# A change to a kernel

A Trainium2 kernel in raw Bass. Each change is traced through the code before it is run; then its result is given, and at the end why.

## The inputs

From the reference program:

~~~python
kernel_name = 'mk_adj_resnorm_d2_adj_r2_864c64'
~~~

The reference program's inputs, by name, type and shape:

~~~text
x: float32 [16, 512, 128]
adj: float32 [16, 512, 512]
L1_gnn_w_se: float32 [3, 128]
L1_gnn_b_se: float32 [3]
L1_gnn_conv1_w: float32 [128, 128, 1]
L1_gnn_bn1_g: float32 [128]
L1_gnn_bn1_b: float32 [128]
L1_gnn_bn1_m: float32 [128]
L1_gnn_bn1_v: float32 [128]
L1_gnn_conv2_w: float32 [128, 128, 17]
L1_gnn_bn2_g: float32 [128]
L1_gnn_bn2_b: float32 [128]
L1_gnn_bn2_m: float32 [128]
L1_gnn_bn2_v: float32 [128]
L1_gnn_w_msg: float32 [128, 128]
L1_gnn_b_msg: float32 [128]
L1_gnn_w_ih: float32 [384, 256]
L1_gnn_b_ih: float32 [384]
L1_gnn_w_hh: float32 [384, 128]
L1_gnn_b_hh: float32 [384]
~~~

## The kernel

This version passes the check below. Parts that the changes do not touch are left out, as marked.

~~~python
from contextlib import ExitStack
import numpy as np
import concourse.bass as bass
from concourse import mybir
F32 = mybir.dt.float32
F32R = mybir.dt.float32r
ALU = mybir.AluOpType
ACT = mybir.ActivationFunctionType
AX = mybir.AxisListType
B, N, D = 16, 512, 128
T = N // 128
SE = 3
TAPS = 17
PAD = TAPS // 2
HT = (TAPS + 1) // 2
HALF = N // 2
HW = HALF + PAD
EPS = 1e-5
MIN_NORM = 1e-15
MAX_NORM = 1.0 - 0.004
ARTANH_MAX = float(np.float32(1 - 1e-07))
SERIES_BELOW = 0.25
SERIES = [1.0 / (2 * k + 1) for k in range(8)]
(V_G1, V_B1, V_M1, V_V1, V_G2, V_B2, V_M2, V_V2, V_IR, V_IZ, V_IN, V_HR, V_HZ, V_HN, V_SE) = range(15)
N_VEC = 15
(C_MU, C_NU, C_AA, C_BA, C_CA, C_AB, C_BB, C_CB) = range(8)
(W_SC1, W_BI1, W_SC2, W_BI2, W_HR, W_HZ, W_N, W_HHN, W_NU, W_T1, W_T2, W_T3, W_T4) = range(13)
# ... lines 28 to 42 left out
def build(nc, x, adj_t, w_conv2, w_gru, w_small, vectors, b_msg, rows_const, ident_in, out):
    with ExitStack() as ctx:
        def sem(name):
            return ctx.enter_context(nc.semaphore(name))
        def sb(name, shape, dt=F32, where=ctx):
            return where.enter_context(nc.sbuf_tensor(name, shape, dt))
        def psum(name):
            return ctx.enter_context(nc.psum_tensor(name, [128, 512], F32))
# ... lines 51 to 53 left out
        bank_x = psum("bank_x")
# ... lines 55 to 57 left out
        adj_sb = [sb(f"adj_sb{i}", [128, T, N]) for i in range(2)]
# ... lines 59 to 69 left out
        der = sb("der", [128, 13])
# ... lines 71 to 85 left out
        y1 = sb("y1", [128, T, 128])
        st1 = sb("st1", [128, T, 6])
        mv1 = sb("mv1", [128, 3, T])
        ve1 = sb("ve1", [128, T])
        rstd1 = sb("rstd1", [128, T])
        x1_rows = [sb(f"x1_rows{i}", [128, T, 128]) for i in range(2)]
# ... lines 92 to 94 left out
        h = sb("h", [128, 3, HW])
        h_hi = sb("h_hi", [128, 3, HW], F32R)
        h_lo = sb("h_lo", [128, 3, HW], F32R)
        x1_bias = sb("x1_bias", [128, N])
        sm = [sb(f"sm{i}", [128, B * T]) for i in range(8)]
        pow_half = sb("pow_half", [128, B * T])
        nbias2 = sb("nbias2", [128, T])
        prep = ExitStack()
        EARLY = 2
        CHUNKS = [(2, 6), (6, 11), (11, B)]
        x_all = [sb(f"x_all{c}", [128, (b1 - b0) * T, 128], where=prep) for c, (b0, b1) in enumerate(CHUNKS)]
        x_sq = [sb(f"x_sq{i}", [128, T, 128], where=prep) for i in range(EARLY)]
        w2_st = sb("w2_st", [128, TAPS, 128], where=prep)
# ... lines 108 to 119 left out
        q_hi = sb("q_hi", [128, N], F32R)
# ... lines 121 to 137 left out
        y2 = sb("y2", [128, T, 128])
        st2 = sb("st2", [128, T, 6])
        mv2 = sb("mv2", [128, 3, T])
        ve2 = sb("ve2", [128, T])
        rstd2 = sb("rstd2", [128, T])
        y_out = [sb(f"y_out{i}", [128, T, 128]) for i in range(2)]
        names = """prep_x0 prep_x1 prep_x2 prep_rows prep_ident prep_bmsg prep_w2 prep_gru prep_small prep_vec adj_in0 adj_in1
            x_in0 x_in1 stored0 stored1
            sq_early sq_done ssum_early ssum_done ss_ready small_step root_done ln_done ln_ready art_done pool_const pad_done
            vec_step vec_eps vec_pow vec_done filt_done filt_split conv_hi_done gru_hi_done small_lo_done conv_lo_done gru_lo_done
            xt_done xt_hi_done xt_lo_done adj_hi_done adj_lo_done pow_ns pow_v1 pow_v2 xd_done
            conv1_done se_done msg_mm ghn_mm conv_p1 conv2_done dist_mm supp_mm srow_mm out_mm nmp_mm
            r_mm z_mm n_mm x1t_mm
            tr_done tz_done h_done smix_done small_hi_done nn_done msg_hi_done ghn_done tatb_done exp_done
            supp_out ss_done th_done xc_hi_done nm_hi_done x1t_out
            un_done npre_done hhi_done hlo_done hsum_done shi_done slo_done q_done qhi_done da_done dadb_done
            msgv_done msglo_done gate_done o_done am_done amhi_done amlo_done norm_done rnorm_done fac_done
            y1_done st1_done mv1_done ve1_done x1_done cz_done cv_done xc_lo_done
            y2_done st2_done mv2_done ve2_done nb2_done out_done nm_lo_done x1t_lo_done""".split()
        S = {n: sem(n) for n in names}
        def at(b, per, k):
            return b * per + k
        xr_dram = x.rearrange("b (t p) d -> b p t d", p=128)
        adj_dram = adj_t.rearrange("b (t p) i -> b p t i", p=128)
        out_dram = out.rearrange("b (t p) d -> b p t d", p=128)
        def row_of(dram, b):
            return dram[b] if isinstance(b, int) else dram[bass.ds(b, 1)].rearrange("a p t d -> (a p) t d")
        def cast_r(ap):
            return ap
        block = ctx.enter_context(nc.Block())
        @block.sync
        def _(sp):
            def load_x(b, par):
                sp.dma_start(x_rows[par][:], row_of(xr_dram, b)).then_inc(S[f"x_in{par}"], 16)
            def load_adj(b, par):
                sp.dma_start(adj_sb[par][:], row_of(adj_dram, b)).then_inc(S[f"adj_in{par}"], 16)
            def load(n, par):
                sp.wait_ge(S["y1_done"], at(n - 2, T, T))
                load_x(n, par)
                sp.wait_ge(S["am_done"], at(n - 2, T, T))
                sp.wait_ge(S["adj_lo_done"], at(n - 2, T, T))
                load_adj(n, par)
            def store(b, par):
                sp.wait_ge(S["out_done"], at(b, T, T))
                sp.dma_start(row_of(out_dram, b), y_out[par][:]).then_inc(S[f"stored{par}"], 16)
            sp.dma_start(vec[:], vectors).then_inc(S["prep_vec"], 16)
            sp.dma_start(rows[:], rows_const).then_inc(S["prep_rows"], 16)
            load_x(0, 0)
            load_x(1, 1)
            load_adj(0, 0)
            sp.dma_start(small_st[:], w_small).then_inc(S["prep_small"], 16)
            sp.dma_start(w2_st[:], w_conv2).then_inc(S["prep_w2"], 16)
            sp.dma_start(ident[:], ident_in).then_inc(S["prep_ident"], 16)
            sp.dma_start(gru_st[:], w_gru).then_inc(S["prep_gru"], 16)
            sp.dma_start(bmsg[:], b_msg.rearrange("(a c d) -> a c d", a=1, c=1).to_broadcast([128, T, 128])
                         ).then_inc(S["prep_bmsg"], 16)
            for c, (b0, b1) in enumerate(CHUNKS):
                sp.dma_start(x_all[c][:], x[b0:b1].rearrange("b (t p) d -> p (b t) d", p=128)
# ... lines 196 to 209 left out
        def _(pool):
# ... lines 211 to 216 left out
            def roots(part, b0, b1):
                pool.wait_ge(S["ss_ready"], part)
                c = slice(b0 * T, b1 * T)
                pool.tensor_tensor(sm[1][:, c], sm[0][:, c], pow_half[:, c], ALU.pow).then_inc(S["root_done"], 1)
            def xt_split(n, par, turn):
                pool.wait_ge(S[f"x_in{par}"], turn)
                if isinstance(n, int):
                    pool.wait_ge(S["art_done"], 1 if n < EARLY else 2)
                if not (isinstance(n, int) and n == 0):
                    pool.wait_ge(S["supp_mm"], n)
                a = art[:, n * T:(n + 1) * T] if isinstance(n, int) else art[:, bass.ds(n * T, T)]
                a_all = a.unsqueeze(2).to_broadcast([128, T, 128])
                pool.tensor_tensor(xt[:], x_rows[par][:], a_all, ALU.mult).then_inc(S["xt_done"], 1)
                pool.tensor_tensor(xt_hi[:], x_rows[par][:], a_all, ALU.mult).then_inc(S["xt_hi_done"], 1)
                pool.wait_ge(S["xt_done"], n + 1)
                pool.wait_ge(S["xt_hi_done"], n + 1)
                pool.tensor_tensor(xt_lo[:], xt[:], xt_hi[:].bitcast(F32), ALU.subtract).then_inc(S["xt_lo_done"], 1)
            def adj_low(n, par):
                for t in range(T):
                    pool.wait_ge(S["adj_hi_done"], at(n, T, t + 1))
                    pool.tensor_tensor(adj_lo[:, t, :], adj_sb[par][:, t, :], adj_hi[:, t, :].bitcast(F32),
                                       ALU.subtract).then_inc(S["adj_lo_done"], 1)
            def front_pows(n):
                pool.wait_ge(S["ss_done"], at(n, T, T))
                pool.tensor_tensor(norm0[:], ss[:], pow_half[:, 0:T], ALU.pow).then_inc(S["pow_ns"], 1)
                pool.wait_ge(S["ve1_done"], n + 1)
                pool.tensor_tensor(rstd1[:], ve1[:], neg_half_pow[:], ALU.pow).then_inc(S["pow_v1"], 1)
            def tail_xd(t, par):
                pool.wait_ge(S["nn_done"], t + 1)
                pool.tensor_tensor(xd[:], x1t[par][:], nn[:], ALU.subtract).then_inc(S["xd_done"], 1)
            def tail_pow(t):
                pool.wait_ge(S["ve2_done"], t + 1)
                pool.tensor_tensor(rstd2[:], ve2[:], neg_half_pow[:], ALU.pow).then_inc(S["pow_v2"], 1)
            def step(b, par, first=False, front=True, ahead=None):
                n, t = b + 1, b - 1
                if not first:
                    tail_xd(t, 1 - par)
                if front:
                    front_pows(n)
                if ahead is not None:
                    xt_split(b + 2, par, ahead)
                if not first:
                    tail_pow(t)
                if ahead is not None:
                    adj_low(b + 2, par)
            roots(1, 0, EARLY)
            adj_low(0, 0)
            xt_split(0, 0, 16)
            front_pows(0)
            xt_split(1, 1, 16)
            adj_low(1, 1)
            roots(2, EARLY, B)
            step(0, 0, first=True, ahead=32)
            with pool.Fori(1, B - 3, 2) as b:
                step(b, 1, ahead=8 * b + 24)
# ... lines 272 to 278 left out
        def _(act):
            act.wait_ge(S["x_in0"], 16)
            act.activation(x_sq[0][:], x_rows[0][:], ACT.Square).then_inc(S["sq_early"], 1)
            act.wait_ge(S["x_in1"], 16)
            act.activation(x_sq[1][:], x_rows[1][:], ACT.Square).then_inc(S["sq_early"], 1)
            def logs(part, b0, b1):
                act.wait_ge(S["ln_ready"], part)
                c = slice(b0 * T, b1 * T)
                act.activation(sm[5][:, c], sm[4][:, c], ACT.Ln).then_inc(S["ln_done"], 1)
            def adj_high(n, par, turn):
                act.wait_ge(S[f"adj_in{par}"], turn)
                if not (isinstance(n, int) and n == 0):
                    act.wait_ge(S["supp_mm"], n)
                for t in range(T):
                    act.activation(adj_hi[:, t, :], adj_sb[par][:, t, :], ACT.Copy).then_inc(S["adj_hi_done"], 1)
            def front_support(n):
                act.wait_ge(S["supp_mm"], n + 1)
                act.activation(supp[:], bank_p[:], ACT.Copy).then_inc(S["supp_out"], 1)
            def front_squares(n):
                act.wait_ge(S["srow_mm"], n + 1)
                for t in range(T):
                    act.activation(supp_sq[:, t, :], bank_x[:, t * 128:(t + 1) * 128], ACT.Square,
                                   accum_out=ss[:, t:t + 1]).then_inc(S["ss_done"], 1)
            def front_tanh(n):
                act.wait_ge(S["norm_done"], n + 1)
                act.activation(th[:], norm[:], ACT.Tanh).then_inc(S["th_done"], 1)
            def front_x1t(n, par):
                act.wait_ge(S["x1t_mm"], n + 1)
                act.activation(x1t_hi[par][:], bank_x[:], ACT.Copy)
                act.activation(x1t[par][:], bank_x[:], ACT.Copy).then_inc(S["x1t_out"], 1)
                act.activation(x1_bias[:], bank_x[:], ACT.Identity, bias=der[:, W_BI2:W_BI2 + 1]
                               ).then_inc(S["x1t_out"], 1)
            def tail_rz(t):
                act.wait_ge(S["r_mm"], t + 1)
                act.activation(tr[:], bank_a[0][:], ACT.Tanh, bias=der[:, W_HR:W_HR + 1], scale=0.5
                               ).then_inc(S["tr_done"], 1)
                act.wait_ge(S["z_mm"], t + 1)
                act.activation(tz[:], bank_a[1][:], ACT.Tanh, bias=der[:, W_HZ:W_HZ + 1], scale=0.5
                               ).then_inc(S["tz_done"], 1)
            def tail_n(t):
                act.wait_ge(S["npre_done"], t + 1)
                act.activation(nn[:], un[:], ACT.Tanh, bias=vec[:, V_IN:V_IN + 1]).then_inc(S["nn_done"], 1)
            def main_h(b):
                act.wait_ge(S["conv1_done"], b + 1)
                act.activation(h[:, 0:2, PAD // 2:PAD // 2 + HALF], bank_x[:].rearrange("p (m g) -> p g m", g=2),
                               ACT.Relu, bias=der[:, W_BI1:W_BI1 + 1], scale=der[:, W_SC1:W_SC1 + 1]
                               ).then_inc(S["h_done"], 1)
            def main_mix(b):
                act.wait_ge(S["se_done"], b + 1)
                act.activation(s_mix[:], bank_y[:], ACT.Identity, bias=der[:, W_NU:W_NU + 1],
                               scale=rows[:, C_MU:C_MU + 1]).then_inc(S["smix_done"], 1)
            def main_ghn(b):
                act.wait_ge(S["ghn_mm"], b + 1)
                act.activation(ghn[:], bank_v[:], ACT.Identity, bias=der[:, W_HHN:W_HHN + 1], scale=0.5
                               ).then_inc(S["ghn_done"], 1)
            def main_msg(b):
                act.wait_ge(S["msgv_done"], b + 1)
                act.activation(msg_hi[:], msg[:], ACT.Relu).then_inc(S["msg_hi_done"], 1)
            def main_tab(b):
                act.wait_ge(S["q_done"], b + 1)
                act.activation(ta[:], q[:], ACT.Identity, bias=rows[:, C_BA:C_BA + 1], scale=rows[:, C_AA:C_AA + 1]
                               ).then_inc(S["tatb_done"], 1)
                act.activation(tb[:], q[:], ACT.Identity, bias=rows[:, C_BB:C_BB + 1], scale=rows[:, C_AB:C_AB + 1]
                               ).then_inc(S["tatb_done"], 1)
            def main_exp(b, t):
                act.wait_ge(S["dist_mm"], at(b, T, t + 1))
                act.activation(e[:, t, :], bank_a[t % 2][:], ACT.Exp, scale=2.0).then_inc(S["exp_done"], 1)
            def main_amhi(b, t):
                act.wait_ge(S["am_done"], at(b, T, t + 1))
                act.activation(am_hi[:, t, :], e[:, t, :], ACT.Copy).then_inc(S["amhi_done"], 1)
            def main_conv_hi(b):
                act.wait_ge(S["cv_done"], b + 1)
                act.activation(xc_hi[:], cv[:], ACT.Relu).then_inc(S["xc_hi_done"], 1)
            def main_nm_hi(b):
                act.wait_ge(S["nmp_mm"], b + 1)
                act.activation(nm_hi[:], bank_y[:], ACT.Copy).then_inc(S["nm_hi_done"], 1)
            def tail_out(t, par, stored):
                act.wait_ge(S["nb2_done"], t + 1)
                if stored is not None:
                    act.wait_ge(S[f"stored{par}"], stored)
                for k in range(T):
                    act.activation(y_out[par][:, k, :], y2[:, k, :], ACT.Identity, bias=nbias2[:, k:k + 1],
                                   scale=rstd2[:, k:k + 1]).then_inc(S["out_done"], 1)
            def step(b, par, first=False, front=True, ahead=None, stored=None):
                n, t = b + 1, b - 1
                if not first:
                    tail_rz(t)
                main_h(b)
                main_mix(b)
                if not first:
                    tail_n(t)
                main_tab(b)
                main_msg(b)
                main_ghn(b)
                if front:
                    front_support(n)
                main_exp(b, 0)
                main_exp(b, 1)
                if front:
                    front_squares(n)
                main_amhi(b, 0)
                main_amhi(b, 1)
                main_exp(b, 2)
                main_exp(b, 3)
                if front:
                    front_tanh(n)
                main_amhi(b, 2)
                main_amhi(b, 3)
                if first:
                    logs(2, EARLY, B)
                main_conv_hi(b)
                main_nm_hi(b)
                if front:
                    front_x1t(n, 1 - par)
                if ahead is not None:
                    adj_high(b + 2, par, ahead)
                if not first:
                    tail_out(t, 1 - par, stored)
            logs(1, 0, EARLY)
            adj_high(0, 0, 16)
            act.wait_ge(S["prep_small"], 16)
            act.activation(small_hi[:], small_st[:], ACT.Copy).then_inc(S["small_hi_done"], 1)
            act.wait_ge(S["filt_split"], 1)
            act.activation(conv_hi[:, 1:3, :, :], filt[:], ACT.Copy).then_inc(S["conv_hi_done"], 1)
            act.activation(conv_hi[:, 0, :, :], w2_st[:, 0:TAPS:2, :], ACT.Copy).then_inc(S["conv_hi_done"], 1)
            act.wait_ge(S["prep_gru"], 16)
            act.activation(gru_hi[:], gru_st[:], ACT.Copy).then_inc(S["gru_hi_done"], 1)
            for c in range(len(CHUNKS)):
                act.wait_ge(S[f"prep_x{c}"], 16)
                act.activation(x_all[c][:], x_all[c][:], ACT.Square).then_inc(S["sq_done"], 1)
                if c == 0:
                    front_support(0)
                    front_squares(0)
                    front_tanh(0)
            act.wait_ge(S["vec_done"], 1)
            front_x1t(0, 0)
            adj_high(1, 1, 16)
            step(0, 0, first=True, ahead=32)
            step(1, 1, ahead=32)
            step(2, 0, ahead=48)
            with act.Fori(3, B - 3, 2) as b:
                step(b, 1, ahead=8 * b + 24, stored=8 * b - 8)
                step(b + 1, 0, ahead=8 * b + 40, stored=8 * b - 8)
            step(B - 3, 1, ahead=16 * (B // 2), stored=8 * (B - 3) - 8)
            step(B - 2, 0, stored=8 * (B - 3) - 8)
            step(B - 1, 1, front=False, stored=8 * (B - 1) - 8)
            tail_rz(B - 1)
            tail_n(B - 1)
            tail_out(B - 1, 1, 8 * (B - 1) - 8)
        @block.vector
        def _(dve):
            steps = [0]
            def small(ins):
                steps[0] += 1
                ins.then_inc(S["small_step"], 1)
                dve.wait_ge(S["small_step"], steps[0])
            for buf in (h, h_hi, h_lo):
                v = buf[:] if buf is h else buf[:].bitcast(F32)
                dve.memset(v[:, :, 0:PAD // 2], 0.0)
                dve.memset(v[:, :, PAD // 2 + HALF:HW], 0.0).then_inc(S["pad_done"], 1)
            dve.wait_ge(S["prep_vec"], 16)
            dve.wait_ge(S["prep_rows"], 16)
            dve.tensor_scalar(der[:, W_T1:W_T1 + 1], vec[:, V_V1:V_V1 + 1], EPS, None, ALU.add).then_inc(S["vec_eps"], 1)
            dve.tensor_scalar(der[:, W_T2:W_T2 + 1], vec[:, V_V2:V_V2 + 1], EPS, None, ALU.add).then_inc(S["vec_eps"], 1)
            def roots_in(part, b0, b1):
                c = slice(b0 * T, b1 * T)
                dve.tensor_scalar(sm[0][:, c], sm[0][:, c], MIN_NORM * MIN_NORM, None, ALU.max
                                  ).then_inc(S["ss_ready"], 1)
# ... lines 447 to 463 left out
            def art_out(part, b0, b1):
                c = slice(b0 * T, b1 * T)
                dve.wait_ge(S["ln_done"], part)
                small(dve.scalar_tensor_tensor(sm[5][:, c], sm[5][:, c], 0.5, sm[2][:, c], ALU.mult, ALU.mult))
                small(dve.tensor_tensor(sm[6][:, c], sm[6][:, c], sm[5][:, c], ALU.subtract))
                small(dve.tensor_tensor(sm[6][:, c], sm[6][:, c], sm[7][:, c], ALU.mult))
                dve.tensor_tensor(art[:, c], sm[5][:, c], sm[6][:, c], ALU.add).then_inc(S["art_done"], 1)
# ... lines 471 to 502 left out
            def front_factor(n):
                dve.wait_ge(S["pow_ns"], n + 1)
                dve.tensor_scalar(norm[:], norm0[:], MIN_NORM, None, ALU.max).then_inc(S["norm_done"], 1)
                dve.wait_ge(S["norm_done"], n + 1)
                dve.reciprocal(rnorm[:], norm[:]).then_inc(S["rnorm_done"], 1)
                dve.wait_ge(S["rnorm_done"], n + 1)
                dve.wait_ge(S["th_done"], n + 1)
                dve.scalar_tensor_tensor(fac[:], th[:], MAX_NORM, rnorm[:], ALU.min, ALU.mult).then_inc(S["fac_done"], 1)
            def front_y1(n, par):
                dve.wait_ge(S["fac_done"], n + 1)
                for t in range(T):
                    dve.scalar_tensor_tensor(y1[:, t, :], bank_x[:, t * 128:(t + 1) * 128], fac[:, t:t + 1],
                                             x_rows[par][:, t, :], ALU.mult, ALU.add).then_inc(S["y1_done"], 1)
            def stats(y, st, mv, ve, b, y_sem, y_per, st_sem, mv_sem, ve_sem):
                for t in range(T):
                    dve.wait_ge(S[y_sem], at(b, y_per, min(t + 1, y_per)))
                    dve.bn_stats(st[:, t, :], y[:, t, :]).then_inc(S[st_sem], 1)
                dve.wait_ge(S[st_sem], at(b, T, T))
                dve.tensor_tensor(mv[:, 0, :], st[:, :, 1], st[:, :, 4], ALU.add)
                dve.tensor_tensor(mv[:, 1, :], st[:, :, 1], st[:, :, 4], ALU.subtract)
                dve.tensor_tensor(mv[:, 2, :], st[:, :, 2], st[:, :, 5], ALU.add).then_inc(S[mv_sem], 1)
                dve.wait_ge(S[mv_sem], at(b, 2, 1))
                dve.tensor_scalar(mv[:, 0, :], mv[:, 0, :], 0.5, None, ALU.mult)
                dve.scalar_tensor_tensor(mv[:, 1, :], mv[:, 1, :], 0.25, mv[:, 1, :], ALU.mult, ALU.mult)
                dve.tensor_scalar(mv[:, 2, :], mv[:, 2, :], 1.0 / D, EPS, ALU.mult, ALU.add).then_inc(S[mv_sem], 1)
                dve.wait_ge(S[mv_sem], at(b, 2, 2))
                dve.tensor_tensor(ve[:], mv[:, 1, :], mv[:, 2, :], ALU.add).then_inc(S[ve_sem], 1)
            def front_x1(n, par):
                if not (isinstance(n, int) and n < 2):
                    dve.wait_ge(S["y2_done"], n - 1)
                dve.wait_ge(S["pow_v1"], n + 1)
                for t in range(T):
                    dve.tensor_scalar(x1_rows[par][:, t, :], y1[:, t, :], mv1[:, 0, t:t + 1], rstd1[:, t:t + 1],
                                      ALU.subtract, ALU.mult).then_inc(S["x1_done"], 1)
            def front_x1lo(n, par):
                dve.wait_ge(S["x1t_out"], at(n, 2, 1))
                dve.tensor_tensor(x1t_lo[par][:], x1t[par][:], x1t_hi[par][:].bitcast(F32), ALU.subtract
                                  ).then_inc(S["x1t_lo_done"], 1)
            def tail_un(t):
                dve.wait_ge(S["tr_done"], t + 1)
                dve.wait_ge(S["ghn_done"], t + 1)
                dve.scalar_tensor_tensor(un[:], tr[:], 1.0, ghn[:], ALU.add, ALU.mult).then_inc(S["un_done"], 1)
                dve.wait_ge(S["un_done"], t + 1)
                dve.wait_ge(S["n_mm"], t + 1)
                dve.tensor_tensor(un[:], bank_p[:], un[:], ALU.add).then_inc(S["npre_done"], 1)
            def tail_o(t):
                dve.wait_ge(S["xd_done"], t + 1)
                dve.wait_ge(S["tz_done"], t + 1)
                dve.scalar_tensor_tensor(xd[:], tz[:], 1.0, xd[:], ALU.add, ALU.mult).then_inc(S["gate_done"], 1)
                dve.wait_ge(S["gate_done"], t + 1)
                dve.scalar_tensor_tensor(o[:], xd[:], 0.5, nn[:], ALU.mult, ALU.add).then_inc(S["o_done"], 1)
            def tail_y2(t, par):
                dve.wait_ge(S["out_mm"], t + 1)
                dve.tensor_tensor(y2[:], bank_w[:].rearrange("p (t d) -> p t d", t=T), x1_rows[par][:], ALU.add
                                  ).then_inc(S["y2_done"], 1)
            def tail_stats(t):
                stats(y2, st2, mv2, ve2, t, "y2_done", 1, "st2_done", "mv2_done", "ve2_done")
            def tail_bias(t):
                dve.wait_ge(S["pow_v2"], t + 1)
                dve.scalar_tensor_tensor(nbias2[:], mv2[:, 0, :], -1.0, rstd2[:], ALU.mult, ALU.mult
                                         ).then_inc(S["nb2_done"], 1)
            def main_h(b):
                dve.wait_ge(S["h_done"], b + 1)
                dve.tensor_copy(h_hi[:, 0:2, :], h[:, 0:2, :]).then_inc(S["hhi_done"], 1)
                dve.wait_ge(S["hhi_done"], b + 1)
                dve.tensor_tensor(h_lo[:, 0:2, :], h[:, 0:2, :], h_hi[:, 0:2, :].bitcast(F32), ALU.subtract
                                  ).then_inc(S["hlo_done"], 1)
                dve.tensor_tensor(h[:, 2, :], h[:, 0, :], h[:, 1, :], ALU.add).then_inc(S["hsum_done"], 1)
                dve.wait_ge(S["hsum_done"], b + 1)
                dve.tensor_copy(h_hi[:, 2, :], h[:, 2, :]).then_inc(S["shi_done"], 1)
                dve.wait_ge(S["shi_done"], b + 1)
                dve.tensor_tensor(h_lo[:, 2, :], h[:, 2, :], h_hi[:, 2, :].bitcast(F32), ALU.subtract
                                  ).then_inc(S["slo_done"], 1)
            def main_q(b):
                dve.wait_ge(S["smix_done"], b + 1)
                dve.scalar_tensor_tensor(q[:], bank_y[:], vec[:, V_SE:V_SE + 1], s_mix[:], ALU.add, ALU.mult
                                         ).then_inc(S["q_done"], 1)
                dve.wait_ge(S["q_done"], b + 1)
                dve.tensor_copy(q_hi[:], q[:]).then_inc(S["qhi_done"], 1)
            def main_dab(b):
                dve.wait_ge(S["qhi_done"], b + 1)
                dve.wait_ge(S["tatb_done"], at(b, 2, 2))
                dve.scalar_tensor_tensor(da[:], q_hi[:].bitcast(F32), rows[:, C_CA:C_CA + 1], ta[:], ALU.mult, ALU.add
                                         ).then_inc(S["da_done"], 1)
                dve.scalar_tensor_tensor(db[:], q_hi[:].bitcast(F32), rows[:, C_CB:C_CB + 1], tb[:], ALU.mult, ALU.add
                                         ).then_inc(S["dadb_done"], 1)
            def main_msgv(b):
                if isinstance(b, int) and b == 0:
                    dve.wait_ge(S["prep_bmsg"], 16)
                dve.wait_ge(S["msg_mm"], b + 1)
                dve.tensor_tensor(msg[:], bank_w[:].rearrange("p (t d) -> p t d", t=T), bmsg[:], ALU.add
                                  ).then_inc(S["msgv_done"], 1)
            def main_msglo(b):
                dve.wait_ge(S["msg_hi_done"], b + 1)
                dve.scalar_tensor_tensor(msg_lo[:], msg[:], 0.0, msg_hi[:].bitcast(F32), ALU.max, ALU.subtract
                                         ).then_inc(S["msglo_done"], 1)
            def main_am(b, par, t):
                dve.wait_ge(S["exp_done"], at(b, T, t + 1))
                dve.tensor_tensor(e[:, t, :], e[:, t, :], adj_sb[par][:, t, :], ALU.mult).then_inc(S["am_done"], 1)
            def main_amlo(b, t):
                dve.wait_ge(S["amhi_done"], at(b, T, t + 1))
                dve.tensor_tensor(am_lo[:, t, :], e[:, t, :], am_hi[:, t, :].bitcast(F32), ALU.subtract
                                  ).then_inc(S["amlo_done"], 1)
# ... lines 606 to 618 left out
            def main_conv_lo(b):
                dve.wait_ge(S["xc_hi_done"], b + 1)
                dve.scalar_tensor_tensor(xc_lo[:], cv[:], 0.0, xc_hi[:].bitcast(F32), ALU.max, ALU.subtract
                                         ).then_inc(S["xc_lo_done"], 1)
            def main_nm_lo(b):
                dve.wait_ge(S["nm_hi_done"], b + 1)
                dve.tensor_tensor(nm_lo[:], bank_y[:], nm_hi[:].bitcast(F32), ALU.subtract).then_inc(S["nm_lo_done"], 1)
            def step(b, par, first=False, front=True):
                n, t = b + 1, b - 1
                if not first:
                    tail_un(t)
                main_h(b)
                main_q(b)
                main_msgv(b)
                main_dab(b)
                if not first:
                    tail_o(t)
                main_msglo(b)
                main_am(b, par, 0)
                main_am(b, par, 1)
                main_amlo(b, 0)
                if front:
                    front_factor(n)
                    front_y1(n, 1 - par)
                    stats(y1, st1, mv1, ve1, n, "y1_done", T, "st1_done", "mv1_done", "ve1_done")
                main_am(b, par, 2)
                main_am(b, par, 3)
                if not first:
                    tail_y2(t, 1 - par)
                main_amlo(b, 1)
                main_amlo(b, 2)
                if front:
                    front_x1(n, 1 - par)
                main_amlo(b, 3)
                if first:
                    dve.wait_ge(S["ssum_done"], len(CHUNKS))
                    art_out(2, EARLY, B)
                main_conv(b)
                main_conv_lo(b)
                if not first:
                    tail_stats(t)
                main_nm_lo(b)
                if front:
                    front_x1lo(n, 1 - par)
                if not first:
                    tail_bias(t)
            for c, (b0, b1) in enumerate(CHUNKS):
                dve.wait_ge(S["sq_done"], c + 1)
                dve.tensor_reduce(sm[0][:, b0 * T:b1 * T], x_all[c][:], AX.X, ALU.add).then_inc(S["ssum_done"], 1)
                if c == 0:
                    front_factor(0)
                    front_y1(0, 0)
                    stats(y1, st1, mv1, ve1, 0, "y1_done", T, "st1_done", "mv1_done", "ve1_done")
                    front_x1(0, 0)
            dve.wait_ge(S["ssum_done"], len(CHUNKS))
            roots_in(2, EARLY, B)
            front_x1lo(0, 0)
            dve.wait_ge(S["gru_hi_done"], 1)
            dve.tensor_tensor(gru_lo[:], gru_st[:], gru_hi[:].bitcast(F32), ALU.subtract).then_inc(S["gru_lo_done"], 1)
            log_in(2, EARLY, B)
            step(0, 0, first=True)
# ... lines 680 to 689 left out
        def _(pe):
            def passes(out_ap, w_hi, w_lo, v_hi, v_lo, start=True, stop=True):
                pe.matmul(out_ap, w_hi, v_hi, start=start, stop=False)
                pe.matmul(out_ap, w_lo, v_hi, start=False, stop=False)
                return pe.matmul(out_ap, w_hi, v_lo, start=False, stop=stop)
            def front_support(n):
                pe.wait_ge(S["xt_lo_done"], n + 1)
                for t in range(T):
                    pe.wait_ge(S["adj_lo_done"], at(n, T, t + 1))
                    last = passes(bank_p[:], xt_hi[:, t, :], xt_lo[:, t, :], adj_hi[:, t, :], adj_lo[:, t, :],
                                  start=t == 0, stop=t == T - 1)
                last.then_inc(S["supp_mm"], 1)
            def front_rows(n):
                pe.wait_ge(S["supp_out"], n + 1)
                for t in range(T):
                    last = pe.transpose(bank_x[:, t * 128:(t + 1) * 128], supp[:, t * 128:(t + 1) * 128], ident[:])
                last.then_inc(S["srow_mm"], 1)
            def front_x1t(n, par):
                for t in range(T):
                    pe.wait_ge(S["x1_done"], at(n, T, t + 1))
                    last = pe.transpose(bank_x[:, t * 128:(t + 1) * 128], x1_rows[par][:, t, :], ident[:])
                last.then_inc(S["x1t_mm"], 1)
            def tail_rows(t):
                pe.wait_ge(S["o_done"], t + 1)
                for k in range(T):
                    last = pe.transpose(bank_w[:, k * 128:(k + 1) * 128], o[:, k * 128:(k + 1) * 128], ident[:])
                last.then_inc(S["out_mm"], 1)
            def conv_part(b, p, which):
                out_ap = (bank_p[:, 0:HALF], bank_c[:, 0:HALF], bank_c[:, HALF:N])[p]
                sig = (2, 1, 0)[p]
                w = conv_lo if which == 1 else conv_hi
                v = h_lo if which == 2 else h_hi
                for s in range(HT):
                    last = pe.matmul(out_ap, w[:, p, s, :], v[:, sig, s:s + HALF],
                                     start=which == 0 and s == 0, stop=which == 2 and s == HT - 1)
                return last
            def dist(b, t):
                pe.matmul(bank_a[t % 2][:], da[:, t * 128:(t + 1) * 128], db[:], start=True, stop=True
                          ).then_inc(S["dist_mm"], 1)
            def gate(out_ap, g, src, v_hi, v_lo, start, stop):
                return passes(out_ap, gru_hi[:, 3 * src + g, :], gru_lo[:, 3 * src + g, :], v_hi, v_lo, start, stop)
            def step(b, par, first=False, front=True):
# ... lines 732 to 759 left out
                    pe.wait_ge(S["tr_done"], b)
                dist(b, 0)
                if not first:
                    pe.wait_ge(S["tz_done"], b)
                dist(b, 1)
                if front:
                    pe.wait_ge(S["h_done"], b + 1)
                    front_rows(n)
                conv_part(b, 1, 2)
                conv_part(b, 2, 0)
                for k in (2, 3):
                    pe.wait_ge(S["exp_done"], at(b, T, k - 1))
                    dist(b, k)
                if not first:
# ... lines 774 to 777 left out
                if not front:
                    pe.wait_ge(S["npre_done"], b)
                pe.wait_ge(S["slo_done"], b + 1)
                conv_part(b, 0, 0)
                conv_part(b, 0, 1)
                conv_part(b, 0, 2).then_inc(S["conv2_done"], 1)
                pe.wait_ge(S["q_done"], b + 1)
                pe.wait_ge(S["msglo_done"], b + 1)
                for k in range(T):
                    pe.wait_ge(S["amlo_done"], at(b, T, k + 1))
                    ins = passes(bank_y[:], msg_hi[:, k, :], msg_lo[:, k, :], am_hi[:, k, :], am_lo[:, k, :],
                                 start=k == 0, stop=k == T - 1)
                ins.then_inc(S["nmp_mm"], 1)
                if front:
                    front_x1t(n, 1 - par)
                pe.wait_ge(S["exp_done"], at(b, T, 4))
                gate(bank_a[0][:], 0, 0, xh[:], xl[:], True, False)
                gate(bank_a[1][:], 1, 0, xh[:], xl[:], True, False)
                pe.wait_ge(S["cv_done"], b + 1)
                pe.wait_ge(S["xc_lo_done"], b + 1)
                gate(bank_a[0][:], 0, 1, xc_hi[:], xc_lo[:], False, False)
                gate(bank_p[:], 2, 1, xc_hi[:], xc_lo[:], True, False)
                gate(bank_a[1][:], 1, 1, xc_hi[:], xc_lo[:], False, False)
                pe.wait_ge(S["nm_lo_done"], b + 1)
                gate(bank_a[0][:], 0, 2, nm_hi[:], nm_lo[:], False, True).then_inc(S["r_mm"], 1)
                gate(bank_p[:], 2, 2, nm_hi[:], nm_lo[:], False, True).then_inc(S["n_mm"], 1)
                gate(bank_a[1][:], 1, 2, nm_hi[:], nm_lo[:], False, True).then_inc(S["z_mm"], 1)
            front_support(0)
            pe.wait_ge(S["prep_ident"], 16)
            front_rows(0)
            front_x1t(0, 0)
# ... lines 809 to 817 left out
def kernel(**inputs):
# ... lines 819 to 845 left out
    args = [nc.dram_tensor(f"in_{k}", a.shape, _mybir.dt.from_np(a.dtype), kind="ExternalInput").ap()
            for k, a in arrays.items()]
    args.append(nc.dram_tensor("out_0", (B, N, D), _mybir.dt.float32, kind="ExternalOutput").ap())
# ... lines 849 to 852 left out
~~~

## The check

Each version is built for the chip and then run in the instruction-level simulator with its race detector on. The run must end, and the outputs must be finite and agree with the reference within bounds. A version can fail by a data race, a semaphore race, a deadlock, NaN or inf, wrong values, a read of memory that it has not written, or a refusal by the build. The simulator fills memory that was never written with NaN and refuses most reads of bytes that still belong to an earlier tile. The race detector takes semaphore waits and drains, with what follows from them, as order. Queue order serves between TensorE's matmuls and transposes, except in the row-tile case below; on another engine it does not order a compute instruction's write after an earlier compute instruction's read, whatever the distance. It also counts as data races, when nothing orders them, two engines on one PSUM bank and 32-partition quadrant, reads included; two matmuls from different row tiles of one tiling mode into one bank and quadrant; and two Pool instructions in which different Q7 cores both read or both write the same 16 partitions, the cores being counted from each operand's start partition. A wait on an engine's compute instruction covers its earlier compute instructions. Most reads of SBUF or PSUM bytes last written under another tensor's name are refused, padding included.

## Change 1, to the kernel above

~~~diff
--- before.py
+++ after.py
@@ -98,6 +98,7 @@
         x1_bias = sb("x1_bias", [128, N])
         sm = [sb(f"sm{i}", [128, B * T]) for i in range(8)]
         pow_half = sb("pow_half", [128, B * T])
+        nbias1 = sb("nbias1", [128, T])
         nbias2 = sb("nbias2", [128, T])
         prep = ExitStack()
         EARLY = 2
@@ -153,7 +154,7 @@
             un_done npre_done hhi_done hlo_done hsum_done shi_done slo_done q_done qhi_done da_done dadb_done
             msgv_done msglo_done gate_done o_done am_done amhi_done amlo_done norm_done rnorm_done fac_done
             y1_done st1_done mv1_done ve1_done x1_done cz_done cv_done xc_lo_done
-            y2_done st2_done mv2_done ve2_done nb2_done out_done nm_lo_done x1t_lo_done""".split()
+            y2_done st2_done mv2_done ve2_done nb1_done nb2_done out_done nm_lo_done x1t_lo_done""".split()
         S = {n: sem(n) for n in names}
         def at(b, per, k):
             return b * per + k
@@ -170,13 +171,19 @@
             def load_x(b, par):
                 sp.dma_start(x_rows[par][:], row_of(xr_dram, b)).then_inc(S[f"x_in{par}"], 16)
             def load_adj(b, par):
-                sp.dma_start(adj_sb[par][:], row_of(adj_dram, b)).then_inc(S[f"adj_in{par}"], 16)
+                for half in range(2):
+                    load_adj_half(b, par, half)
+            def load_adj_half(b, par, half):
+                tiles = slice(half * T // 2, (half + 1) * T // 2)
+                sp.dma_start(adj_sb[par][:, tiles, :], row_of(adj_dram, b)[:, tiles, :]
+                             ).then_inc(S[f"adj_in{par}"], 16)
             def load(n, par):
                 sp.wait_ge(S["y1_done"], at(n - 2, T, T))
                 load_x(n, par)
-                sp.wait_ge(S["am_done"], at(n - 2, T, T))
-                sp.wait_ge(S["adj_lo_done"], at(n - 2, T, T))
-                load_adj(n, par)
+                for half in range(2):
+                    sp.wait_ge(S["am_done"], at(n - 2, T, (half + 1) * T // 2))
+                    sp.wait_ge(S["adj_lo_done"], at(n - 2, T, (half + 1) * T // 2))
+                    load_adj_half(n, par, half)
             def store(b, par):
                 sp.wait_ge(S["out_done"], at(b, T, T))
                 sp.dma_start(row_of(out_dram, b), y_out[par][:]).then_inc(S[f"stored{par}"], 16)
@@ -231,14 +238,23 @@
                 pool.wait_ge(S["xt_done"], n + 1)
                 pool.wait_ge(S["xt_hi_done"], n + 1)
                 pool.tensor_tensor(xt_lo[:], xt[:], xt_hi[:].bitcast(F32), ALU.subtract).then_inc(S["xt_lo_done"], 1)
-            def adj_low(n, par):
-                for t in range(T):
+            def adj_low(n, par, tiles=range(T)):
+                for t in tiles:
                     pool.wait_ge(S["adj_hi_done"], at(n, T, t + 1))
                     pool.tensor_tensor(adj_lo[:, t, :], adj_sb[par][:, t, :], adj_hi[:, t, :].bitcast(F32),
                                        ALU.subtract).then_inc(S["adj_lo_done"], 1)
-            def front_pows(n):
+            def main_hsum(b):
+                pool.wait_ge(S["h_done"], b + 1)
+                pool.tensor_tensor(h[:, 2, :], h[:, 0, :], h[:, 1, :], ALU.add).then_inc(S["hsum_done"], 1)
+                pool.tensor_tensor(h_hi[:, 2, :], h[:, 0, :], h[:, 1, :], ALU.add).then_inc(S["shi_done"], 1)
+                pool.wait_ge(S["hsum_done"], b + 1)
+                pool.wait_ge(S["shi_done"], b + 1)
+                pool.tensor_tensor(h_lo[:, 2, :], h[:, 2, :], h_hi[:, 2, :].bitcast(F32), ALU.subtract
+                                   ).then_inc(S["slo_done"], 1)
+            def front_pow_norm(n):
                 pool.wait_ge(S["ss_done"], at(n, T, T))
                 pool.tensor_tensor(norm0[:], ss[:], pow_half[:, 0:T], ALU.pow).then_inc(S["pow_ns"], 1)
+            def front_pow_rstd(n):
                 pool.wait_ge(S["ve1_done"], n + 1)
                 pool.tensor_tensor(rstd1[:], ve1[:], neg_half_pow[:], ALU.pow).then_inc(S["pow_v1"], 1)
             def tail_xd(t, par):
@@ -251,18 +267,25 @@
                 n, t = b + 1, b - 1
                 if not first:
                     tail_xd(t, 1 - par)
-                if front:
-                    front_pows(n)
+                main_hsum(b)
+                if ahead is not None and not first:
+                    xt_split(b + 2, par, ahead)
+                if front:
+                    front_pow_norm(n)
+                    front_pow_rstd(n)
+                if ahead is not None and first:
+                    xt_split(b + 2, par, ahead)
                 if ahead is not None:
-                    xt_split(b + 2, par, ahead)
+                    adj_low(b + 2, par, (0, 1))
                 if not first:
                     tail_pow(t)
                 if ahead is not None:
-                    adj_low(b + 2, par)
+                    adj_low(b + 2, par, (2, 3))
             roots(1, 0, EARLY)
             adj_low(0, 0)
             xt_split(0, 0, 16)
-            front_pows(0)
+            front_pow_norm(0)
+            front_pow_rstd(0)
             xt_split(1, 1, 16)
             adj_low(1, 1)
             roots(2, EARLY, B)
@@ -285,11 +308,11 @@
                 act.wait_ge(S["ln_ready"], part)
                 c = slice(b0 * T, b1 * T)
                 act.activation(sm[5][:, c], sm[4][:, c], ACT.Ln).then_inc(S["ln_done"], 1)
-            def adj_high(n, par, turn):
-                act.wait_ge(S[f"adj_in{par}"], turn)
+            def adj_high(n, par, turn, half):
+                act.wait_ge(S[f"adj_in{par}"], turn - 16 + 16 * half)
                 if not (isinstance(n, int) and n == 0):
                     act.wait_ge(S["supp_mm"], n)
-                for t in range(T):
+                for t in range(half * T // 2, (half + 1) * T // 2):
                     act.activation(adj_hi[:, t, :], adj_sb[par][:, t, :], ACT.Copy).then_inc(S["adj_hi_done"], 1)
             def front_support(n):
                 act.wait_ge(S["supp_mm"], n + 1)
@@ -302,6 +325,13 @@
             def front_tanh(n):
                 act.wait_ge(S["norm_done"], n + 1)
                 act.activation(th[:], norm[:], ACT.Tanh).then_inc(S["th_done"], 1)
+            def front_x1(n, par):
+                if not (isinstance(n, int) and n < 2):
+                    act.wait_ge(S["y2_done"], n - 1)
+                act.wait_ge(S["nb1_done"], n + 1)
+                for t in range(T):
+                    act.activation(x1_rows[par][:, t, :], y1[:, t, :], ACT.Identity, bias=nbias1[:, t:t + 1],
+                                   scale=rstd1[:, t:t + 1]).then_inc(S["x1_done"], 1)
             def front_x1t(n, par):
                 act.wait_ge(S["x1t_mm"], n + 1)
                 act.activation(x1t_hi[par][:], bank_x[:], ACT.Copy)
@@ -320,9 +350,10 @@
                 act.activation(nn[:], un[:], ACT.Tanh, bias=vec[:, V_IN:V_IN + 1]).then_inc(S["nn_done"], 1)
             def main_h(b):
                 act.wait_ge(S["conv1_done"], b + 1)
-                act.activation(h[:, 0:2, PAD // 2:PAD // 2 + HALF], bank_x[:].rearrange("p (m g) -> p g m", g=2),
-                               ACT.Relu, bias=der[:, W_BI1:W_BI1 + 1], scale=der[:, W_SC1:W_SC1 + 1]
-                               ).then_inc(S["h_done"], 1)
+                for buf, done in ((h, "h_done"), (h_hi, "hhi_done")):
+                    act.activation(buf[:, 0:2, PAD // 2:PAD // 2 + HALF], bank_x[:].rearrange("p (m g) -> p g m", g=2),
+                                   ACT.Relu, bias=der[:, W_BI1:W_BI1 + 1], scale=der[:, W_SC1:W_SC1 + 1]
+                                   ).then_inc(S[done], 1)
             def main_mix(b):
                 act.wait_ge(S["se_done"], b + 1)
                 act.activation(s_mix[:], bank_y[:], ACT.Identity, bias=der[:, W_NU:W_NU + 1],
@@ -336,6 +367,7 @@
                 act.activation(msg_hi[:], msg[:], ACT.Relu).then_inc(S["msg_hi_done"], 1)
             def main_tab(b):
                 act.wait_ge(S["q_done"], b + 1)
+                act.activation(q_hi[:], q[:], ACT.Copy).then_inc(S["qhi_done"], 1)
                 act.activation(ta[:], q[:], ACT.Identity, bias=rows[:, C_BA:C_BA + 1], scale=rows[:, C_AA:C_AA + 1]
                                ).then_inc(S["tatb_done"], 1)
                 act.activation(tb[:], q[:], ACT.Identity, bias=rows[:, C_BB:C_BB + 1], scale=rows[:, C_AB:C_AB + 1]
@@ -386,16 +418,21 @@
                 main_amhi(b, 3)
                 if first:
                     logs(2, EARLY, B)
+                if ahead is not None:
+                    adj_high(b + 2, par, ahead, 0)
+                if front:
+                    front_x1(n, 1 - par)
                 main_conv_hi(b)
+                if ahead is not None:
+                    adj_high(b + 2, par, ahead, 1)
                 main_nm_hi(b)
                 if front:
                     front_x1t(n, 1 - par)
-                if ahead is not None:
-                    adj_high(b + 2, par, ahead)
                 if not first:
                     tail_out(t, 1 - par, stored)
             logs(1, 0, EARLY)
-            adj_high(0, 0, 16)
+            adj_high(0, 0, 32, 0)
+            adj_high(0, 0, 32, 1)
             act.wait_ge(S["prep_small"], 16)
             act.activation(small_hi[:], small_st[:], ACT.Copy).then_inc(S["small_hi_done"], 1)
             act.wait_ge(S["filt_split"], 1)
@@ -410,16 +447,18 @@
                     front_support(0)
                     front_squares(0)
                     front_tanh(0)
+            front_x1(0, 0)
             act.wait_ge(S["vec_done"], 1)
             front_x1t(0, 0)
-            adj_high(1, 1, 16)
-            step(0, 0, first=True, ahead=32)
-            step(1, 1, ahead=32)
-            step(2, 0, ahead=48)
+            adj_high(1, 1, 32, 0)
+            adj_high(1, 1, 32, 1)
+            step(0, 0, first=True, ahead=64)
+            step(1, 1, ahead=64)
+            step(2, 0, ahead=96)
             with act.Fori(3, B - 3, 2) as b:
-                step(b, 1, ahead=8 * b + 24, stored=8 * b - 8)
-                step(b + 1, 0, ahead=8 * b + 40, stored=8 * b - 8)
-            step(B - 3, 1, ahead=16 * (B // 2), stored=8 * (B - 3) - 8)
+                step(b, 1, ahead=16 * b + 48, stored=8 * b - 8)
+                step(b + 1, 0, ahead=16 * b + 80, stored=8 * b - 8)
+            step(B - 3, 1, ahead=32 * (B // 2), stored=8 * (B - 3) - 8)
             step(B - 2, 0, stored=8 * (B - 3) - 8)
             step(B - 1, 1, front=False, stored=8 * (B - 1) - 8)
             tail_rz(B - 1)
@@ -527,13 +566,10 @@
                 dve.tensor_scalar(mv[:, 2, :], mv[:, 2, :], 1.0 / D, EPS, ALU.mult, ALU.add).then_inc(S[mv_sem], 1)
                 dve.wait_ge(S[mv_sem], at(b, 2, 2))
                 dve.tensor_tensor(ve[:], mv[:, 1, :], mv[:, 2, :], ALU.add).then_inc(S[ve_sem], 1)
-            def front_x1(n, par):
-                if not (isinstance(n, int) and n < 2):
-                    dve.wait_ge(S["y2_done"], n - 1)
+            def front_bias(n):
                 dve.wait_ge(S["pow_v1"], n + 1)
-                for t in range(T):
-                    dve.tensor_scalar(x1_rows[par][:, t, :], y1[:, t, :], mv1[:, 0, t:t + 1], rstd1[:, t:t + 1],
-                                      ALU.subtract, ALU.mult).then_inc(S["x1_done"], 1)
+                dve.scalar_tensor_tensor(nbias1[:], mv1[:, 0, :], -1.0, rstd1[:], ALU.mult, ALU.mult
+                                         ).then_inc(S["nb1_done"], 1)
             def front_x1lo(n, par):
                 dve.wait_ge(S["x1t_out"], at(n, 2, 1))
                 dve.tensor_tensor(x1t_lo[par][:], x1t[par][:], x1t_hi[par][:].bitcast(F32), ALU.subtract
@@ -562,23 +598,13 @@
                 dve.scalar_tensor_tensor(nbias2[:], mv2[:, 0, :], -1.0, rstd2[:], ALU.mult, ALU.mult
                                          ).then_inc(S["nb2_done"], 1)
             def main_h(b):
-                dve.wait_ge(S["h_done"], b + 1)
-                dve.tensor_copy(h_hi[:, 0:2, :], h[:, 0:2, :]).then_inc(S["hhi_done"], 1)
                 dve.wait_ge(S["hhi_done"], b + 1)
                 dve.tensor_tensor(h_lo[:, 0:2, :], h[:, 0:2, :], h_hi[:, 0:2, :].bitcast(F32), ALU.subtract
                                   ).then_inc(S["hlo_done"], 1)
-                dve.tensor_tensor(h[:, 2, :], h[:, 0, :], h[:, 1, :], ALU.add).then_inc(S["hsum_done"], 1)
-                dve.wait_ge(S["hsum_done"], b + 1)
-                dve.tensor_copy(h_hi[:, 2, :], h[:, 2, :]).then_inc(S["shi_done"], 1)
-                dve.wait_ge(S["shi_done"], b + 1)
-                dve.tensor_tensor(h_lo[:, 2, :], h[:, 2, :], h_hi[:, 2, :].bitcast(F32), ALU.subtract
-                                  ).then_inc(S["slo_done"], 1)
             def main_q(b):
                 dve.wait_ge(S["smix_done"], b + 1)
                 dve.scalar_tensor_tensor(q[:], bank_y[:], vec[:, V_SE:V_SE + 1], s_mix[:], ALU.add, ALU.mult
                                          ).then_inc(S["q_done"], 1)
-                dve.wait_ge(S["q_done"], b + 1)
-                dve.tensor_copy(q_hi[:], q[:]).then_inc(S["qhi_done"], 1)
             def main_dab(b):
                 dve.wait_ge(S["qhi_done"], b + 1)
                 dve.wait_ge(S["tatb_done"], at(b, 2, 2))
@@ -637,18 +663,19 @@
                 main_am(b, par, 0)
                 main_am(b, par, 1)
                 main_amlo(b, 0)
+                main_amlo(b, 1)
                 if front:
                     front_factor(n)
                     front_y1(n, 1 - par)
-                    stats(y1, st1, mv1, ve1, n, "y1_done", T, "st1_done", "mv1_done", "ve1_done")
                 main_am(b, par, 2)
                 main_am(b, par, 3)
+                if front:
+                    stats(y1, st1, mv1, ve1, n, "y1_done", T, "st1_done", "mv1_done", "ve1_done")
                 if not first:
                     tail_y2(t, 1 - par)
-                main_amlo(b, 1)
                 main_amlo(b, 2)
                 if front:
-                    front_x1(n, 1 - par)
+                    front_bias(n)
                 main_amlo(b, 3)
                 if first:
                     dve.wait_ge(S["ssum_done"], len(CHUNKS))
@@ -669,7 +696,7 @@
                     front_factor(0)
                     front_y1(0, 0)
                     stats(y1, st1, mv1, ve1, 0, "y1_done", T, "st1_done", "mv1_done", "ve1_done")
-                    front_x1(0, 0)
+                    front_bias(0)
             dve.wait_ge(S["ssum_done"], len(CHUNKS))
             roots_in(2, EARLY, B)
             front_x1lo(0, 0)
@@ -763,7 +790,7 @@
                     pe.wait_ge(S["tz_done"], b)
                 dist(b, 1)
                 if front:
-                    pe.wait_ge(S["h_done"], b + 1)
+                    pe.wait_ge(S["hhi_done"], b + 1)
                     front_rows(n)
                 conv_part(b, 1, 2)
                 conv_part(b, 2, 0)
@@ -788,11 +815,11 @@
                     ins = passes(bank_y[:], msg_hi[:, k, :], msg_lo[:, k, :], am_hi[:, k, :], am_lo[:, k, :],
                                  start=k == 0, stop=k == T - 1)
                 ins.then_inc(S["nmp_mm"], 1)
-                if front:
-                    front_x1t(n, 1 - par)
                 pe.wait_ge(S["exp_done"], at(b, T, 4))
                 gate(bank_a[0][:], 0, 0, xh[:], xl[:], True, False)
                 gate(bank_a[1][:], 1, 0, xh[:], xl[:], True, False)
+                if front:
+                    front_x1t(n, 1 - par)
                 pe.wait_ge(S["cv_done"], b + 1)
                 pe.wait_ge(S["xc_lo_done"], b + 1)
                 gate(bank_a[0][:], 0, 1, xc_hi[:], xc_lo[:], False, False)
~~~

### Trace

1. The diff, in order.
   - `nbias1` [128, T] is added beside `nbias2`, before `prep`. Semaphore `nb1_done` is added.
   - SP: each adjacency load becomes two DMAs of two tiles, both adding 16 to `adj_in{par}`. In `load` each half has its own waits on `am_done` and `adj_lo_done`.
   - Pool: `adj_low` takes a tile list. `main_hsum` arrives with `hsum_done`, `shi_done`, `slo_done`. `front_pows` splits in two, and `step` is reordered.
   - ACT: `adj_high` is halved, with a wait at `turn - 16 + 16 * half`. `front_x1` arrives. `main_h` writes both `h` and `h_hi`. `main_tab` writes `q_hi`. Turn constants double.
   - DVE: `front_x1` becomes `front_bias`; the copies into `h_hi` and `q_hi` and the sum plane go. `stats` and `main_amlo(b, 1)` move.
   - PE: `front_rows` is gated by `hhi_done`; `front_x1t` moves behind the first two `bank_a` gates.

2. Turn constants. Each image adds 32 to its parity's semaphore. Image 0 is 0..32, image 2 ends at 64 (`ahead=64` in step 0), image 3 at 64 (step 1), image 4 at 96 (step 2). In the loop at b=3, image 5 is the third odd load: 16·3+48 = 96. Image 6 is the fourth even load: 16·3+80 = 128. At B-3 = 13, image 15 is the eighth odd load: 32·8 = 256. Half 0 waits for 16 less each time. The totals agree.

3. Does reaching the half-0 value prove half 0 has landed? At the start, `load_adj(0, 0)` runs `load_adj_half(0, 0, 0)` and `load_adj_half(0, 0, 1)` with no wait between. Both DMAs do `.then_inc(S["adj_in0"], 16)`. ACT then does `adj_high(0, 0, 32, 0)`, a wait for `adj_in0 >= 16`. The Trainium skill's DMA page says that each engine posts its own +1, that completion is not FIFO per issuing engine, and that two in-flight DMAs on one semaphore let the later one's early increments fill the count. Eight increments from half 0 and eight from half 1 meet 16 while tiles 0 and 1 are partly unwritten. So that wait can be met by different increments. Nothing printed holds back the second DMA until the first has completed or ACT has passed its wait.

4. Does the steady state differ? In `load(n, par)` half 1 is issued after `am_done` and `adj_lo_done` at `at(n - 2, T, 4)`. Take n=3: these are 8 and 8, from image 1. ACT's half-0 wait for image 3 is in `step(1, ...)` after `main_amhi(1, 3)`, which itself waits for `am_done >= 8`. Thus half 1 may be issued before ACT reaches its wait at 48, and half 0 need not have completed. The last load, image 15, has the same form with wait 240. The same overlap is open throughout. In the old code each image had one DMA per semaphore, and the next load waited on `adj_lo_done`, which lies downstream of ACT's wait; the split removes that property.

5. Does the half-1 wait (32, 64, ...) carry the fault too? By then the full sum of both DMAs is needed, and the next pair is issued only after `adj_lo_done` for the same tiles. Half 0 of image n+2 needs `adj_lo_done` at `at(n, T, 2)`, and that does not need ACT to have passed the half-1 wait of image n. It also needs `am_done(n, 2)`, in step n, by which time ACT has long passed `adj_high(n, ..., 1)` in step n-2. That wait is sound.

6. `x1_rows` on ACT: write-after-read against `tail_y2`? `act.wait_ge(S["y2_done"], n - 1)` covers image n-2. Its operands `y1`, `rstd1` and `nbias1` come through `nb1_done`, which follows `pow_v1` and the stats. For the next image, `rstd1` is rewritten after `ss_done`, which ACT raises after `front_x1`; `y1` after `fac_done`, which needs `th_done`, also later on ACT. `nbias1` is rewritten after `pow_v1`, further along the same chain. Closed.

7. `main_hsum` on Pool reads whole planes of `h`, pads included. Are the DVE memsets ordered before it? ACT waited `nb1_done` in `front_x1(0, 0)`, a DVE instruction after the memsets, and `h_done` comes later on ACT. Pool's F32R write of `h_hi[:, 2, :]` has the form of `xt_hi`, is in SBUF, and starts at partition 0 like the rest, so cores match. Before the next image rewrites these planes, PE has waited `slo_done` and finished its second convolution ahead of the next `conv1_done`; the issuing lines for conv1 are left out.

8. `h_hi` planes 0 and 1 are now written by ACT from `bank_x`; `front_rows` overwrites that bank only after `hhi_done`, which covers both reads. DVE's `h_lo` waits `hhi_done`, and that covers `h_done`. `q_hi` on ACT waits `q_done`, which DVE raises after the previous `main_dab`, its printed reader; any PE reader is in left-out lines.

9. Do the reordered queues form a cycle? ACT's `adj_high(b + 2, par, ahead, 0)` needs SP to issue after `am_done(b, 2)` and `adj_lo_done` of image b, both reached by then; the SP loop order is left out. Half 1 sits behind `main_conv_hi(b)`, whose `cv_done` does not need it. Pool does `adj_low` (0, 1) first, then `tail_pow`, then (2, 3). `stats` after `main_am(b, par, 3)` needs `exp_done` for tile 3, which ACT issues before `front_tanh`. PE's `front_x1t` behind the gates needs only `exp_done` at 4 tiles and then `x1_done`; ACT reaches `front_x1` without it. No cycle appears.

10. Weighing. The added SBUF is 16 bytes per partition, and the operands are of kinds the engines already take. The only fault is the shared `adj_in{par}`: two unordered DMAs, with ACT waiting for the first 16 of 32. It is present from the first image, whatever the schedule. A data race on `adj_sb` tiles 0 and 1 follows from it, but the ambiguous wait is the root and concerns the semaphore itself. The forecast is that the detector reports a semaphore race on the first half-0 wait.

Verdict before the run: it fails with a semaphore race (chance of passing: 6 in 100).

### Result

The version failed with a semaphore race.

~~~text
SemaphoreRace: Activation (I-427) waits for semaphore $110 adj_in0 >= 16, which can be met by SP (I-56) (incremented it to 16) and also by SP (I-57) (incremented it to 32): on hardware the wait may pass after either.
~~~

## Trying a fix

Step 3 found this fault. I-56 and I-57 are SP's two half loads of image 0, bringing `adj_in0` to 16 and 32; I-427 is ACT's half-0 wait for 16. Each half needs its own semaphore. Step 4's overlap shows that later images and `adj_in1` need the same separation.

~~~diff
--- before.py
+++ after.py
@@ -144,5 +144,5 @@
         y_out = [sb(f"y_out{i}", [128, T, 128]) for i in range(2)]
         names = """prep_x0 prep_x1 prep_x2 prep_rows prep_ident prep_bmsg prep_w2 prep_gru prep_small prep_vec adj_in0 adj_in1
-            x_in0 x_in1 stored0 stored1
+            adj_in2 adj_in3 x_in0 x_in1 stored0 stored1
             sq_early sq_done ssum_early ssum_done ss_ready small_step root_done ln_done ln_ready art_done pool_const pad_done
             vec_step vec_eps vec_pow vec_done filt_done filt_split conv_hi_done gru_hi_done small_lo_done conv_lo_done gru_lo_done
@@ -177,5 +177,5 @@
                 tiles = slice(half * T // 2, (half + 1) * T // 2)
                 sp.dma_start(adj_sb[par][:, tiles, :], row_of(adj_dram, b)[:, tiles, :]
-                             ).then_inc(S[f"adj_in{par}"], 16)
+                             ).then_inc(S[f"adj_in{par + 2 * half}"], 16)
             def load(n, par):
                 sp.wait_ge(S["y1_done"], at(n - 2, T, T))
@@ -310,5 +310,5 @@
                 act.activation(sm[5][:, c], sm[4][:, c], ACT.Ln).then_inc(S["ln_done"], 1)
             def adj_high(n, par, turn, half):
-                act.wait_ge(S[f"adj_in{par}"], turn - 16 + 16 * half)
+                act.wait_ge(S[f"adj_in{par + 2 * half}"], turn)
                 if not (isinstance(n, int) and n == 0):
                     act.wait_ge(S["supp_mm"], n)
@@ -432,6 +432,6 @@
                     tail_out(t, 1 - par, stored)
             logs(1, 0, EARLY)
-            adj_high(0, 0, 32, 0)
-            adj_high(0, 0, 32, 1)
+            adj_high(0, 0, 16, 0)
+            adj_high(0, 0, 16, 1)
             act.wait_ge(S["prep_small"], 16)
             act.activation(small_hi[:], small_st[:], ACT.Copy).then_inc(S["small_hi_done"], 1)
@@ -451,13 +451,13 @@
             act.wait_ge(S["vec_done"], 1)
             front_x1t(0, 0)
-            adj_high(1, 1, 32, 0)
-            adj_high(1, 1, 32, 1)
-            step(0, 0, first=True, ahead=64)
-            step(1, 1, ahead=64)
-            step(2, 0, ahead=96)
+            adj_high(1, 1, 16, 0)
+            adj_high(1, 1, 16, 1)
+            step(0, 0, first=True, ahead=32)
+            step(1, 1, ahead=32)
+            step(2, 0, ahead=48)
             with act.Fori(3, B - 3, 2) as b:
-                step(b, 1, ahead=16 * b + 48, stored=8 * b - 8)
-                step(b + 1, 0, ahead=16 * b + 80, stored=8 * b - 8)
-            step(B - 3, 1, ahead=32 * (B // 2), stored=8 * (B - 3) - 8)
+                step(b, 1, ahead=8 * b + 24, stored=8 * b - 8)
+                step(b + 1, 0, ahead=8 * b + 40, stored=8 * b - 8)
+            step(B - 3, 1, ahead=16 * (B // 2), stored=8 * (B - 3) - 8)
             step(B - 2, 0, stored=8 * (B - 3) - 8)
             step(B - 1, 1, front=False, stored=8 * (B - 1) - 8)
~~~

Each semaphore now counts one half of one parity, 16 per image. Its next DMA waits for `adj_lo_done` of those tiles, which follows ACT's wait, so no later increment can meet it. The totals run 16, 32, 48 and end at 128 for image 15. Two more semaphores, 119 named in all, should fit in 256. The remaining risk is a second fault in the moved work, whose conv1 and SP loop lines are left out; a pass is likely. Chance of passing: 85 in 100.

The patched version passed the check.

The run confirms that a semaphore per parity and half removes the reported race, and that the rest of the change passes alongside it; the patched version was not run on a chip. The patch cures the fault: both half loads may still be in flight together and no wait is added. It gives up no part of the change and costs two semaphores. No hunk was tested alone.

## Why change 1 failed

The deciding rule is in the message and in the Trainium skill's DMA page: a partial total over two DMAs in flight on one semaphore proves neither of them complete. Before the change one DMA per image stood behind each count, and the next on that semaphore waited for `adj_lo_done`, behind ACT's wait.

A chip would be harmed too: ACT could copy tiles 0 and 1 before half 0 has fully landed. The DMA page reports such stale reads as observed on trn2.

The trace in hindsight. The forecast before the run was right, by the real cause, and step 3 decided it. The message confirms this for image 0. Step 4's steady-state overlap, with waits at 48 and 240, follows from the printed `load` but has no run of its own. The turn totals in step 2 (64, 64, 96, then 96, 128, 256) recount correctly. Steps 7, 8 and 9 name left-out lines (conv1's issue, any PE reader of `q_hi`, the SP loop). The patched version keeps those hunks, so the simulator accepts them there; that settles nothing for the chip.

To carry over. When several DMAs add to the same semaphore, as after one is split, check whether a wait for a partial total can be met by a later DMA's increments while both are in flight. The wait is sound where each increment that it does not count is ordered after the wait, or after the increments that it counted.
